# A change to a kernel

A Trainium2 kernel in raw Bass. Each change is traced through the code before it is run; then its result is given, and at the end why.

## The inputs

From the reference program:

~~~python
kernel_name = 'mk_gnn_ffn_d1_gnn_r8_df4d04'
~~~

The reference program's inputs, by name, type and shape:

~~~text
x: float32 [12500, 256]
src: int32 [200000]
dst: int32 [200000]
L0_gnn_W1: float32 [256, 256]
L0_gnn_b1: float32 [256]
L0_gnn_W2: float32 [256, 256]
L0_gnn_b2: float32 [256]
L0_gnn_W3: float32 [256, 256]
L0_gnn_b3: float32 [256]
L0_ffn_W_gat: float32 [256, 16]
L0_ffn_att_src: float32 [4, 4]
L0_ffn_att_dst: float32 [4, 4]
L0_ffn_b_gat: float32 [16]
L0_ffn_ln_gamma: float32 [16]
L0_ffn_ln_beta: float32 [16]
L0_ffn_W1: float32 [4, 256, 512]
L0_ffn_b1: float32 [4, 512]
L0_ffn_W2: float32 [4, 512, 256]
L0_ffn_b2: float32 [4, 256]
L0_ffn_edge_index: int32 [2, 131072]
~~~

## The kernel

This version passes the check below. Parts that the changes do not touch are left out, as marked.

~~~python
from contextlib import ExitStack
import concourse.bass as bass
from concourse import mybir
ALU = mybir.AluOpType
ACT = mybir.ActivationFunctionType
F32 = mybir.dt.float32
BF16 = mybir.dt.bfloat16
I32 = mybir.dt.int32
AX = mybir.AxisListType
P = 128
U = 16
SRC_BITS = 14
# ... lines 13 to 21 left out
        self.eng, self.sem, self.n = eng, sem, 0
# ... lines 23 to 26 left out
def build(nc, x, src, dst, gnn_w, gnn_b, w_gat, att_src, att_dst, b_gat, ln_gamma, ln_beta,
          ew1, eb1, ew2, eb2, edges2, out):
    N, D = x.shape
    NB = -(-N // P)
    TAIL = N - (NB - 1) * P
    KD = D // P
    NE, _, HID = ew1.shape
# ... lines 34 to 44 left out
    PAIRS = NB // 2
    assert 4 * LAPS * U + sum(LAST) == C1 and max(LAST) <= U and len(LAST) <= 4 and 0 < REST1 <= C1
# ... lines 47 to 52 left out
    key_dram = nc.dram_tensor("sorted_keys", (P * 2048,), I32).ap()
# ... lines 54 to 56 left out
    y_dram = nc.dram_tensor("expert_rows", (NB * P, NE, D), F32).ap()
    dst_dram = nc.dram_tensor("sorted_targets", (E1P // SEARCH, SEARCH), I32).ap()
    with ExitStack() as ctx:
# ... lines 60 to 62 left out
        def sem(name):
            s = nc.alloc_semaphore(name=name)
            phase_sems.append(s)
            return s
# ... lines 67 to 80 left out
        ones = sb("ones", [P, P])
        zeros = sb("zeros", [P, P])
        part = sb("partition_number", [P, 1])
        idx = [sb("idx1", [P, C1], I32), sb("idx2", [P, COLS2], I32)]
        keep1 = sb("keep_within_node", [P, C1])
        carry_from = sb("carry_from_partition", [P, P])
        fix_at = sb("row_of_leading_run", [P, 1], I32)
        take1 = sb("last_edge_of_gnn_node", [P, NB], I32)
        staged = sb("staged_indices", [P, 4, U], I32)
        unsorted_i = sb("unsorted_flag", [P, 1], I32)
        dinv = sb("dinv", [P, NB])
# ... lines 92 to 104 left out
        put_at = sb("first_edge_of_node", [P, NB], I32)
        take_at = sb("last_edge_of_node", [P, NB], I32)
        lonely = sb("node_without_edges", [P, NB])
        lead = sb("leading_run", [P, 4], I32)
# ... lines 109 to 112 left out
        gates = sb("gates", [P, NB, NE])
# ... lines 114 to 140 left out
        def make_hots(dve, rows, halves, lo16, hi16, s_made, s_free):
            lo, hi = hot_tiles(rows)
            dve.sem_inc(s_free, 2)
            with dve.Fori(0, halves // 2) as g:
                for a in range(2):
                    dve.wait_ge(s_free, g * 2 + (a + 1))
                    at = bass.ds(g * (2 * U) + a * U, U)
                    nc.vector.tensor_tensor(lo[a], iota_rep[0:rows],
                                            lo16[0:rows, at].unsqueeze(1).broadcast_to([rows, P, U]), ALU.is_equal)
                    nc.vector.tensor_tensor(hi[a], iota_rep[0:rows, 0:NB],
                                            hi16[0:rows, at].unsqueeze(1).broadcast_to([rows, NB, U]),
# ... lines 152 to 175 left out
        def partition_bits(link, pi, bits_i, bits, flips):
            link(nc.vector.tensor_copy(pi, part[:]))
# ... lines 178 to 184 left out
        def sort_keys(dve, link, keys, C, upper, bits, flips, t, s_turn, s_back, first=0):
# ... lines 186 to 188 left out
            for k in range(1, depth + 1):
                if k < depth:
                    lo = 2 if k == 1 else 1 << (k - 1)
                    hi = 4 if k == 1 else 3 << (k - 1)
                    mid = a.rearrange("p (g w) -> p g w", w=2 << k)[:, :, lo:hi]
                    link(nc.vector.tensor_scalar(mid, mid, -1.0, None, ALU.mult))
# ... lines 195 to 218 left out
        def sorted_in(keys, C):
            depth = C.bit_length() - 1
            return keys[sum(range(1, depth + 1)) + sum(j + 1 + depth for j in range(7)) & 1]
        def turn_keys(pe, keys, C, s_turn, s_back, first=0):
            depth = C.bit_length() - 1
            a, b = keys
            if sum(range(1, depth + 1)) % 2:
# ... lines 226 to 237 left out
        def exchange_parted(low, high, d, to, d_next):
            for t, op in enumerate((ALU.min, ALU.max)):
# ... lines 240 to 257 left out
        def sort_keys_parted(dve, link, whole, parts, turned_ps, C, low, bits, flips, t, s_turn, s_back):
# ... lines 259 to 261 left out
            def step(halves, d, d_next):
# ... lines 263 to 267 left out
            for k in range(1, depth + 1):
                d = 1 << (k - 1)
                if k == 1:
                    mid = whole.rearrange("p (g w) -> p g w", w=4)[:, :, 2:4]
                    link(nc.vector.tensor_scalar(mid, mid, -1.0, None, ALU.mult))
                elif k < depth:
                    for side in range(2):
                        mid = here[side].rearrange("p (g t r) -> p g t r", t=2, r=d)[:, :, 1 - side]
                        ins = nc.vector.tensor_scalar(mid, mid, -1.0, None, ALU.mult)
# ... lines 277 to 283 left out
                for j in range(k - 1, -1, -1):
                    d_next = 1 << (j - 1) if j else None if k == depth else 1 << k
                    step(parted_halves(whole, 1) if k == 1 else compact(1 << j), 1 << j, d_next)
                    yield
            for k in range(7):
                link(nc.vector.tensor_scalar(whole, whole, flips[:, k:k + 1], None, ALU.mult))
                for top in (k, depth - 1):
# ... lines 291 to 294 left out
                    for j in range(top, -1, -1):
                        d_next = 1 << (j - 1) if j else None
                        if j == top:
# ... lines 298 to 300 left out
                            step((low_here, higher), 1 << j, d_next)
                        else:
                            step(compact(1 << j), 1 << j, d_next)
# ... lines 304 to 310 left out
        class SecondGraph:
            def __init__(self):
                C = COLS2
                at = [P * U // 2, 0]
                def area(n, dt=F32, of=0):
                    home = (work[:], HG[:].rearrange("p b f -> p (b f)"))[of]
                    a = home[:, at[of]:at[of] + n]
                    at[of] += n
                    assert at[of] <= (2 * U * D, NB * GW)[of]
                    return a.bitcast(dt) if dt != F32 else a
                self.dst_i, self.src_i, self.tmp_i = area(C, I32), area(C, I32), area(C, I32)
# ... lines 322 to 327 left out
                self.column_at = at[1]
                self.column = area(C, F32, 1)
                self.pi, self.bits_i = area(1, I32), area(8, I32)
# ... lines 331 to 334 left out
                self.dump_at = at[0] - 2 * NB
# ... lines 336 to 342 left out
            def on_sync(self, sp):
                sp.dma_start(self.dst_i, edges2[1].rearrange("(p c) -> p c", p=P)).then_inc(self.s_in, 16)
                sp.dma_start(self.src_i, edges2[0].rearrange("(p c) -> p c", p=P)).then_inc(self.s_in, 16)
                sp.dma_start(first_dram[0:E2].rearrange("(p a b) f -> p a (b f)", p=P, a=32),
                             zeros[:].unsqueeze(1).broadcast_to([P, 32, P])).then_inc(self.s_z, 16)
                sp.dma_start(run_dram[E2:E2 + P], zeros[:, 0:RW]).then_inc(self.s_z, 16)
            def on_tensor(self, pe):
# ... lines 350 to 356 left out
                nc.tensor.matmul(ps[:, 6, 0:NB], ones[:], self.cnt, start=True, stop=True)
                nc.tensor.matmul(ps[:, 6, NB:2 * NB], lower[:], self.cnt, start=True, stop=True).then_inc(self.s_pre, 1)
            def on_vector(self, dve):
# ... lines 360 to 382 left out
                link(nc.vector.tensor_scalar(self.keys.bitcast(I32), src_i, KEY_BASE, None, ALU.bitwise_or))
# ... lines 384 to 388 left out
                for h in range(C // U):
                    yield
                    dve.wait_ge(self.s_used, h + 1)
                    at = slice(h * U, (h + 1) * U)
                    nc.vector.tensor_tensor(lo[h % 2], iota_ps.unsqueeze(2).broadcast_to([P, P, U]),
                                            lo16[:, at].unsqueeze(1).broadcast_to([P, P, U]), ALU.is_equal)
                    yield
                    nc.vector.tensor_tensor(hi[h % 2], iota_ps[:, 0:NB].unsqueeze(2).broadcast_to([P, NB, U]),
                                            hi16[:, at].unsqueeze(1).broadcast_to([P, NB, U]),
# ... lines 398 to 404 left out
                ki = self.keys.bitcast(I32)
# ... lines 406 to 430 left out
                nc.vector.tensor_scalar(tt0, firstf, -1.0, float(C - 1), ALU.add, ALU.min)
# ... lines 432 to 445 left out
                link(nc.vector.scalar_tensor_tensor(tt0, part[:], float(C), tt0, ALU.mult, ALU.add))
                nc.vector.tensor_copy(lead[:, 1:2], tt0)
                link(nc.vector.tensor_scalar(tt1, part[:], float(E2), None, ALU.add))
# ... lines 449 to 474 left out
        PER = NB // CHUNKS
        assert PER * CHUNKS == NB
        def moments(link, ready, sl=slice(0, NB)):
            st, m = stats[:, sl], mv[:, sl]
# ... lines 479 to 485 left out
        def order_and_normalise(src_ap, dst_ap):
            at = [P * U // 2]
            def area(n, dt=F32):
                a = work[:, at[0]:at[0] + n]
                at[0] += n
# ... lines 491 to 497 left out
            dst_i, tmp_i, column = area(C, I32), area(C, I32), area(C)
            rises = dst_f = tmp_i.bitcast(F32)
            keep = keep1[:]
            follow_i = area(1, I32)
            pi, bits_i = area(1, I32), area(8, I32)
# ... lines 503 to 508 left out
            assert at[0] <= second.dump_at
# ... lines 510 to 516 left out
            block_at = free[:, o:o + NB].bitcast(I32)
# ... lines 518 to 525 left out
            number = free[:, o:o + NB].bitcast(I32)
            assert o + NB <= NB * GW
            found = spare[:, 0:NB * SEARCH].bitcast(I32).rearrange("p (b s) -> p b s", s=SEARCH)
# ... lines 529 to 539 left out
            s_found = [ctx.enter_context(nc.semaphore(f"blocks_in{c}")) for c in range(CHUNKS)]
# ... lines 541 to 546 left out
            with nc.Block() as block:
# ... lines 548 to 563 left out
                def _(pool):
# ... lines 565 to 567 left out
                    nc.gpsimd.memset(ones[:], 1.0)
# ... lines 569 to 576 left out
                    nc.gpsimd.iota(part[:], pattern=[[0, 1]], base=0, channel_multiplier=1,
# ... lines 578 to 588 left out
                def _(dve):
# ... lines 590 to 595 left out
                    nc.vector.tensor_copy(iota_rep, iota[:].unsqueeze(2).broadcast_to([P, P, U]))
# ... lines 597 to 612 left out
                def _(pe):
                    pe.wait_ge(s_c, 1)
                    pe.wait_ge(s_all, 1)
                    nc.tensor.matmul(ps[:, 0, 0:1], ones[:], breaks, start=True, stop=True).then_inc(s_brk, 1)
# ... lines 617 to 620 left out
            with nc.Block() as block:
                @block.sync
                def _(sp):
                    def run():
                        sp.wait_ge(s_sorted, 1)
                        sp.dma_start(key_dram.rearrange("(p c) -> p c", p=P), sorted_in(keys, CK).bitcast(I32)).then_inc(s_kept, 16)
# ... lines 627 to 630 left out
                def _(dve):
                    def run():
# ... lines 633 to 636 left out
                        nc.vector.memset(keys[0].bitcast(I32)[:, C:CK], KEY_BASE | (1 << 2 * SRC_BITS) - 1)
                        link(nc.vector.tensor_scalar(keys[0].bitcast(I32)[:, 0:C], dst_i, KEY_BASE, None, ALU.bitwise_or))
# ... lines 639 to 652 left out
            with nc.Block() as block:
                @block.sync
                def _(sp):
# ... lines 656 to 658 left out
                    for j in range(2):
                        sp.dma_start(sums_dram[E1P + j * P:E1P + (j + 1) * P].rearrange("p (a f) -> p a f", f=P),
                                     zeros[:].unsqueeze(1).broadcast_to([P, D // P, P])).then_inc(s_z, 16)
                    for i in range(3):
                        sp.dma_start(gw_sb[:, i], gnn_w[i].rearrange("(k p) n -> p k n", p=P)).then_inc(s_w, 16)
                        sp.dma_start(gb_sb[:, i], gnn_b[i].rearrange("(a n) -> a n", a=1).broadcast_to([P, D])).then_inc(s_w, 16)
                    sp.dma_start(wg_sb[:, :, 0:HE], w_gat.rearrange("(k p) n -> p k n", p=P)).then_inc(s_w, 16)
                    for i, v in enumerate((att_src.rearrange("h e -> (h e)"), att_dst.rearrange("h e -> (h e)"),
                                           b_gat, ln_gamma, ln_beta)):
                        sp.dma_start(row16[:, i], v.rearrange("(a n) -> a n", a=1).broadcast_to([P, HE])).then_inc(s_w, 16)
                    sp.dma_start(eb1_sb[:].rearrange("p (e k) -> p e k", e=NE), eb1.rearrange("e (k p) -> p e k", p=P), allow_slow_non_contiguous=True).then_inc(s_w, 16)
                    for c in range(CHUNKS):
                        end = (c + 1) * PER
                        for s, mine in zip(s_t0, (by_dve, by_act)):
                            sp.wait_ge(s, sum(b < end for b in mine))
                        at = slice(c * PER * P, (c + 1) * PER * P)
                        sp.dma_start(table[at].rearrange("(b p) f -> p b f", p=P),
# ... lines 676 to 680 left out
                def _(pool):
                    pool.wait_ge(s_put, 16)
                    pool.wait_ge(s_blk, 1)
                    for c in range(CHUNKS):
                        for b in range(bounds[c], bounds[c + 1]):
                            nc.gpsimd.indirect_dma_start(
                                out=found[:, b], out_offset=None, in_=dst_dram,
                                in_offset=bass.IndirectOffsetOnAxis(ap=block_at[:, b:b + 1], axis=0)).then_inc(s_found[c], 16)
                @block.vector
                def _(dve):
                    link = Chain(dve, s_d3)
                    sampled = dst_i.rearrange("p (j s) -> p j s", s=SEARCH)[:, :, 0]
                    nc.vector.memset(lo16[:, SAMPLES:PADDED], float(NO_DST))
                    nc.vector.memset(hi16[:, SAMPLES:PADDED], float(NO_DST))
                    nc.vector.memset(blocks[:, NB:NB + 1], float(E1P // SEARCH))
# ... lines 696 to 714 left out
                    for c in range(CHUNKS):
                        sl, new = tiles_of(c), slice(bounds[c], bounds[c + 1])
# ... lines 717 to 721 left out
                        moments(link, s_ag, sl)
                        dve.wait_ge(s_found[c], 16 * n)
                        link(nc.vector.tensor_tensor(less[:, 0:n], found[:, new], number[:, new].unsqueeze(2).broadcast_to([P, n, SEARCH]),
                                                     ALU.is_lt))
# ... lines 726 to 728 left out
                        link(nc.vector.reciprocal(rstd[:, sl], rstd[:, sl]))
                        dve.wait_ge(s_innn, c + 1)
                        link(nc.vector.tensor_tensor(t[:, sl], ps[:, 7, P + c * PER:P + (c + 1) * PER], inside[:, sl], ALU.subtract))
                        link(nc.vector.scalar_tensor_tensor(cnt[:, sl], apart[:, sl], float(SEARCH), t[:, sl], ALU.mult, ALU.add))
                        dve.sem_inc(s_cc, 1)
                        dve.wait_ge(s_sq, c + 1)
                        link(nc.vector.reciprocal(dinv[:, sl], dinv[:, sl]))
                        link(nc.vector.tensor_tensor(rstd[:, sl], rstd[:, sl], dinv[:, sl], ALU.mult))
                        link(nc.vector.scalar_tensor_tensor(shift[:, sl], mv[:, sl, 0], -1.0, rstd[:, sl], ALU.mult, ALU.mult))
# ... lines 738 to 742 left out
                    nc.vector.tensor_copy(heads, dst_f[:, 0:1].broadcast_to([P, P]))
# ... lines 744 to 753 left out
                    nc.vector.tensor_scalar(tt0, firstf, -1.0, float(C - 1), ALU.add, ALU.min)
# ... lines 755 to 765 left out
                    link(nc.vector.scalar_tensor_tensor(tt0, part[:], float(C), tt0, ALU.mult, ALU.add))
                    link(nc.vector.tensor_scalar(tt1, part[:], float(E1P + P), None, ALU.add))
# ... lines 768 to 771 left out
                    link(nc.vector.scalar_tensor_tensor(begin, blocks[:, 0:NB], float(SEARCH), inside[:, 0:NB], ALU.mult, ALU.add))
                    link(nc.vector.tensor_scalar(has, cnt, 1.0, None, ALU.min))
                    link(nc.vector.tensor_tensor(t, begin, cnt, ALU.add))
                    link(nc.vector.tensor_scalar(t, t, -float(E1P + 1), None, ALU.add))
                    link(nc.vector.tensor_tensor(t, t, has, ALU.mult))
                    link(nc.vector.tensor_scalar(t, t, float(E1P), None, ALU.add))
                    link(nc.vector.tensor_copy(take1[:], t))
                @block.tensor
                def _(pe):
                    count_hots(pe, P, HALVES, ps[:, 5, 0:NB], s_hot, s_free, s_cnt)
                    pe.wait_ge(s_cc, 1)
                    nc.tensor.matmul(ps[:, 6, 0:NB], ones[:], cnt, start=True, stop=True)
# ... lines 784 to 798 left out
                def _(act):
                    act.dma_start(dst_dram.rearrange("(p j) s -> p (j s)", p=P), dst_i).then_inc(s_put, 16)
                    for c in range(CHUNKS):
                        sl = tiles_of(c)
                        act.wait_ge(s_ag, c + 1)
                        nc.scalar.activation(rstd[:, sl], mv[:, sl, 1], ACT.Sqrt, bias=eps[:, 0:1]).then_inc(s_sqr, 1)
                        act.wait_ge(s_cc, c + 2)
                        nc.scalar.activation(dinv[:, sl], cnt[:, sl], ACT.Sqrt, bias=ones[:, 0:1]).then_inc(s_sq, 1)
# ... lines 807 to 826 left out
        folded = gates[:].rearrange("p b e -> p (b e)")[:, 0:2 * KD * HE].rearrange("p (w k e) -> p w k e", w=2, k=KD)
# ... lines 828 to 838 left out
        s_sums = [ctx.enter_context(nc.semaphore(f"node_sums_in{r}")) for r in range(4)]
        s_fixout = ctx.enter_context(nc.semaphore("gnn_fix_rows_out"))
        def layer(l, s_stored=None):
# ... lines 842 to 866 left out
            tails = [(4 * LAPS + j, j, LAPS, size, 4 * LAPS * U + sum(LAST[:j])) for j, size in enumerate(LAST)]
            groups = lambda size: -(-size // 4)
            copies = 4 * 4 * LAPS + sum(groups(size) for size in LAST)
            row_base = [l * 16 * (U * LAPS + sum(t[3] for t in tails if t[1] == r)) for r in range(4)]
# ... lines 871 to 873 left out
            def on_scalar(act):
                act.sem_inc(s_free, FREE)
                def put(m, r):
                    nc.scalar.copy(staged[:, r], idx[0][:, bass.ds(m * U, U)]).then_inc(s_stg, 1)
# ... lines 878 to 935 left out
                def keep(n, r):
                    act.wait_ge(s_u, n + 5)
                    for a in range(2):
                        b = n * 2 + a
                        ins = nc.scalar.activation(acc[:, bass.ds(b * D, D)], ust[:, r, a], ACT.Copy,
                                                   scale=dinv[:, bass.ds(b, 1)])
                    ins.then_inc(s_a, 1)
                skewed(act, PAIRS, (0, turned), (4, activate), (5, keep), period=4)
            def on_gpsimd(pool):
# ... lines 945 to 947 left out
                def gather(m, r):
# ... lines 949 to 952 left out
                    for k in range(U):
                        nc.gpsimd.indirect_dma_start(
                            out=rows_in[r][:, k], out_offset=None, in_=table,
                            in_offset=bass.IndirectOffsetOnAxis(ap=staged[:, r, k:k + 1], axis=0),
# ... lines 957 to 960 left out
                for m, r, uses, size, c in tails:
                    pool.wait_ge(s_c, m * U + (U + 1))
                    for k in range(size):
                        nc.gpsimd.indirect_dma_start(
                            out=rows_in[r][:, k], out_offset=None, in_=table,
                            in_offset=bass.IndirectOffsetOnAxis(ap=idx[0][:, c + k:c + k + 1], axis=0),
# ... lines 967 to 970 left out
                nc.gpsimd.indirect_dma_start(
                    out=sums_dram, out_offset=bass.IndirectOffsetOnAxis(ap=fix_at[:, 0:1], axis=0),
                    in_=run_fixed, in_offset=None, compute_op=ALU.add).then_inc(s_fixout, 16)
                pool.wait_ge(s_fixout, 16 * (l + 1))
                for n in range(PAIRS):
                    if n >= 4:
                        pool.wait_ge(s_sums[n % 4], node_base[n % 4] + 32 * (n // 4))
                    for b in (2 * n, 2 * n + 1):
                        nc.gpsimd.indirect_dma_start(
                            out=acc[:, b * D:(b + 1) * D], out_offset=None, in_=sums_dram,
                            in_offset=bass.IndirectOffsetOnAxis(ap=take1[:, b:b + 1], axis=0)).then_inc(s_sums[n % 4], 16)
                if last:
                    for n in range(PAIRS):
                        pool.wait_ge(s_hc, n + 3)
                        for b in (2 * n, 2 * n + 1):
                            nc.gpsimd.indirect_dma_start(
                                out=first_dram, out_offset=bass.IndirectOffsetOnAxis(ap=put_at[:, b:b + 1], axis=0),
                                in_=HG[:, b, CH:GW], in_offset=None).then_inc(s_put, 16)
# ... lines 989 to 1052 left out
            def on_vector(dve):
                if last:
                    link = Chain(dve, s_lk)
                    for w in range(2):
                        link(nc.vector.tensor_tensor(folded[:, w], wg_sb[:, :, 0:HE],
                                                     row16[:, w].unsqueeze(1).broadcast_to([P, KD, HE]), ALU.mult))
# ... lines 1059 to 1084 left out
                if last:
# ... lines 1086 to 1095 left out
                    def bias(n):
# ... lines 1097 to 1099 left out
                        for a in range(2):
                            ins = nc.vector.scalar_tensor_tensor(ust[:, n % 4, a], ps[:, 2 + n % 2, a * D:(a + 1) * D],
                                                                 dinv[:, n * 2 + a:n * 2 + a + 1], gb_sb[:, l],
# ... lines 1103 to 1135 left out
                def add(n, r):
# ... lines 1137 to 1139 left out
                    nc.vector.tensor_tensor(flat2(zst[:, r]), acc[:, bass.ds(n * 2 * D, 2 * D)], flat2(selfs[:, r]),
                                            ALU.add).then_inc(s_z, 1)
                def bias(n, r):
                    dve.wait_ge(s_y, n + 5)
                    dve.wait_ge(s_a, n + 1)
                    for a in range(2):
                        ins = nc.vector.scalar_tensor_tensor(ust[:, r, a], ps[:, 4 + r, a * D:(a + 1) * D],
                                                             dinv[:, bass.ds(n * 2 + a, 1)], gb_sb[:, l],
# ... lines 1148 to 1151 left out
            def on_sync(sp):
# ... lines 1153 to 1156 left out
                def out_chunk(slot, size, c, done):
                    hold(sp, s_free, done)
                    sp.dma_start(sums_rows[:, bass.ds(c, size)], sums_out[slot][:, 0:size]).then_inc(s_out[slot], 16)
# ... lines 1160 to 1199 left out
                def own(n, r):
                    if not (isinstance(n, int) and n < 4):
                        hold(sp, s_z, n - 3)
                    sp.dma_start(selfs[:, r], table[bass.ds(n * 2 * P, 2 * P)].rearrange("(a p) f -> p a f", p=P)).then_inc(s_self[r], 16)
                def store(n, r):
                    hold(sp, s_a, n + 5)
                    sp.dma_start(table[bass.ds(n * 2 * P, 2 * P)].rearrange("(a p) f -> p a f", p=P),
                                 acc[:, bass.ds(n * 2 * D, 2 * D)].rearrange("p (a f) -> p a f", a=2)).then_inc(s_o, 16)
# ... lines 1208 to 1213 left out
        after = layer(1, first[5])
# ... lines 1215 to 1247 left out
        starts = [sum(PARTS[:i]) for i in range(NC)]
        assert sum(PARTS) == COLS2
        turns = [(NC + 1 - r) // 2 for r in range(2)]
        at = [0]
        def area(*shape):
# ... lines 1253 to 1255 left out
            a = acc[:, at[0]:at[0] + n]
            at[0] += n
# ... lines 1258 to 1264 left out
        at[0] += NH * CC
        pw = ps[:, 6:8].rearrange("p w (h c) -> p w h c", h=NH)
        xs = area(HE, CC)
        scanned = at[0]
        run = area(2, CC, RW)
        y0 = at[0]
        yst = area(4, 2, D)
        tails = area(3, CH)
        ends_m, ends_s = area(P + 1), area(P + 1)
        ends_e, ends_x, ends_t = area(2, P), area(P), area(P)
        fix, fixed = stats_flat[:, 0:RW], stats_flat[:, RW:2 * RW]
        fix_m, fix_e = area(NH), area(2, NH)
        fix_t = area(2, CH)
        x1t = area(2, 2, D)
# ... lines 1279 to 1288 stand in the diff
        o = SLOTS * 2 * D
        ring_y = [acc[:, o + j * slot:o + (j + 1) * slot] for j in range(2)]
        ring_y += [work[:, j * slot:(j + 1) * slot] for j in range(4)]
        free = onehot[:].rearrange("p a u m -> p (a u m)")
        ring_y += [free[:, j * slot:(j + 1) * slot] for j in range(2)]
        ring_y.append(acc[:, y0:y0 + slot])
        ring_y = [v.rearrange("p (a e f) -> p a e f", a=2, e=NE) for v in ring_y]
        o += 2 * slot
        small = acc[:, o:o + 2 * NB * HE].rearrange("p (a b e) -> p a b e", a=2, b=NB)
        o += 2 * NB * HE
        diags = [gw_sb[:].rearrange("p l k n -> p (l k n)")[:, 0:2 * NE * P], acc[:, o:o + 2 * NE * P]]
        diags = [v.rearrange("p (a e n) -> p a e n", a=2, e=NE) for v in diags]
        o += 2 * NE * P
# ... lines 1302 to 1307 stand in the diff
        node_rows = acc[:, scanned:scanned + NB * RW].rearrange("p (b f) -> p b f", f=RW)
        o = scanned + NB * RW
        sums = acc[:, o:o + NB * CH].rearrange("p (b f) -> p b f", f=CH)
        o += NB * CH
        u16 = acc[:, o:o + NB * HE].rearrange("p (b e) -> p b e", b=NB)
        assert o + NB * HE <= y0
        first_rows = run.rearrange("p a b c -> p (a b c)")[:, 0:COLS2 * NH].rearrange("p (c f) -> p c f", f=NH)
        first_lead = fix
        o = NE * KH * D + NE * D
        xt = work[:, o:o + 2 * 2 * D].rearrange("p (r a k n) -> p r a k n", r=2, a=2, k=KD)
        o += 2 * 2 * D
        hid = work[:, o:o + 2 * KH * 2 * P].rearrange("p (r k n) -> p r k n", r=2, k=KH)
        assert o + 2 * KH * 2 * P <= 2 * U * D
        s_lead = sem("lead_rows_in")
        PART = CC // 4
        s_rows = [[sem(f"edge_rows_in{r}_{j}") for j in range(4)] for r in range(2)]
        rows_due = lambda i, j: 16 * sum(max(0, min(PART, PARTS[k] - j * PART)) for k in range(i % 2, i + 1, 2))
        s_took, s_first, s_ade = sem("edge_rows_used"), sem("first_scores_in"), sem("target_scores_spread")
        s_sc, s_exp, s_run = sem("scores"), sem("exps"), sem("chunk_done")
        s_out = [sem(f"chunk_out{r}") for r in range(2)]
        s_top, s_fixrow, s_fixput = sem("tops_copied"), sem("fix_rows_in"), sem("fix_rows_out")
        s_node = [sem(f"node_rows_in{q}") for q in range(len(SPANS))]
# ... lines 1330 to 1335 stand in the diff
        s_gates, s_diag, s_mix = sem("gates_ready"), sem("diagonals_made"), sem("pair_mixed")
        s_tail, s_tailt, s_ende, s_endt, s_fixd, s_fixe, s_fixo = (sem(c) for c in (
            "tails_ready", "tails_turned", "ends_scores", "ends_exps", "ends_turned", "fix_scores", "fix_exps"))
        s_end2, s_fixed = sem("ends_to_turn"), sem("fix_done")
        s_c = sem("edge_chain")
        s_xt = [sem(f"xn_t_in{r}") for r in range(2)]
        s_yo = [sem(f"y_out{r}") for r in range(4)]
        s_up, s_gl, s_dn, s_yc = (sem(c) for c in ("up_done", "gelu_done", "down_done", "expert_stored"))
        LAG = 6
        scan_at, exps_at, keep_at = {}, {}, {}
        for i in range(NC - 2):
            g = LAG * (i + 1)
# ... lines 1348 to 1354 left out
        with nc.Block() as block:
            @block.gpsimd
            def _(pool):
# ... lines 1358 to 1360 left out
                nc.gpsimd.indirect_dma_start(
                    out=first_lead, out_offset=None, in_=gat_table,
                    in_offset=bass.IndirectOffsetOnAxis(ap=lead[:, 0:1], axis=0)).then_inc(s_lead, 16)
                for i in range(NC):
                    if i >= 2:
                        pool.wait_ge(s_took, i - 1)
                    for c in range(PARTS[i]):
                        nc.gpsimd.indirect_dma_start(
                            out=rows[:, i % 2, c], out_offset=None, in_=gat_table,
                            in_offset=bass.IndirectOffsetOnAxis(ap=idx[1][:, starts[i] + c:starts[i] + c + 1], axis=0),
                        ).then_inc(s_rows[i % 2][c // PART], 16)
                for r in range(2):
                    pool.wait_ge(s_out[r], 16 * turns[r])
                nc.gpsimd.indirect_dma_start(
                    out=fix, out_offset=None, in_=run_dram,
                    in_offset=bass.IndirectOffsetOnAxis(ap=lead[:, 1:2], axis=0)).then_inc(s_fixrow, 16)
                pool.wait_ge(s_fixed, 1)
                nc.gpsimd.indirect_dma_start(
                    out=run_dram, out_offset=bass.IndirectOffsetOnAxis(ap=lead[:, 2:3], axis=0),
                    in_=fixed, in_offset=None).then_inc(s_fixput, 16)
                pool.wait_ge(s_fixput, 16)
                for b in range(NB):
# ... lines 1383 to 1388 stand in the diff
            def _(sp):
                on_sync(sp)
                def load(g):
                    sp.dma_start(xt[:, g % 2].rearrange("p a k n -> p a (k n)"),
                                 xnt_dram[g * 2:g * 2 + 2].rearrange("a p f -> p a f")).then_inc(s_xt[g % 2], 16)
                def load_x1(g):
                    sp.dma_start(x1t[:, g % 2], x1_dram[g * 2 * P:(g * 2 + 2) * P].rearrange("(a p) f -> p a f", p=P)).then_inc(s_x1[g % 2], 16)
                def load_rows(g):
                    r = g % SLOTS
                    sp.dma_start(ring_y[r], y_dram[g * 2 * P:(g * 2 + 2) * P].rearrange("(a p) e f -> p a e f", p=P)).then_inc(s_yin[r], 16)
                load(0)
                for x in range(NE):
                    sp.dma_start(w1[:, x], ew1[x].rearrange("(k p) n -> p k n", p=P)).then_inc(s_ew[x], 16)
                    sp.dma_start(w2[:, x], ew2[x].rearrange("(k p) n -> p k n", p=P)).then_inc(s_ew[x], 16)
                    if x == 0:
                        sp.dma_start(b2.rearrange("p e n -> p (e n)"), eb2.rearrange("(a e) n -> a (e n)", a=1).broadcast_to([P, NE * D])).then_inc(s_b2, 16)
                load_x1(0)
                load(1)
                for g in range(PAIRS):
                    for x in range(NE):
# ... lines 1409 to 1414 left out
                        sp.dma_start(y_dram[g * 2 * P:(g * 2 + 2) * P, x].rearrange("(a p) f -> p a f", p=P),
                                     yst[:, x]).then_inc(s_yo[x], 16)
                        if (g, x) == (PAIRS - 1, 0):
                            sp.wait_ge(s_run, NC)
                            load_rows(0)
                            load_rows(1)
                for x in range(NE):
                    sp.wait_ge(s_yo[x], 16 * PAIRS)
                for g in range(2, SLOTS):
                    load_rows(g)
                for g in range(PAIRS):
                    r = g % SLOTS
                    sp.wait_ge(s_step, steps_until[g + 1])
                    if g < PAIRS - 1:
                        sp.dma_start(out[g * 2 * P:(g * 2 + 2) * P].rearrange("(a p) f -> p a f", p=P),
                                     ring_x[:, r]).then_inc(s_rout[r], 16)
# ... lines 1431 to 1437 stand in the diff
                    sp.wait_ge(s_rout[r], 16 * ((PAIRS - 1 - r) // SLOTS + 1 + (r == (PAIRS - 1) % SLOTS)))
            @block.tensor
            def _(pe):
                on_tensor(pe)
                def down(g, x):
                    pe.wait_ge(s_gl, g * NE + (x + 3))
                    pe.wait_ge(s_yc, g * NE + (x + 1))
                    for a in range(2):
                        to = ps[:, 4 + x % 2, a * D:(a + 1) * D]
                        for m in range(KH):
                            mm = nc.tensor.matmul(to, hid[:, x % 2, m, a * P:(a + 1) * P], w2[:, x, m],
# ... lines 1449 to 1472 left out
                        for j in range(3):
                            mm = nc.tensor.transpose(ps[0:CH, 6, j * P:(j + 1) * P], tails[:, j], ident[:])
                        mm.then_inc(s_tailt, 1)
                def turn_ends(x):
                    if x == 0:
                        pe.wait_ge(s_end2, 1)
                        nc.tensor.transpose(ps[:, 7, 0:CH], ends_s[0:CH, 0:P], ident[0:CH, 0:CH])
                        nc.tensor.transpose(ps[:, 7, CH:2 * CH], ends_m[0:CH, 0:P], ident[0:CH, 0:CH]).then_inc(s_fixd, 1)
                body(PAIRS - 3, 0, (PAIRS - 3) // 2 + 1)
                body(PAIRS - 2, 1, (PAIRS - 3) // 2 + 1, turn_tails)
                body(PAIRS - 1, 0, (PAIRS - 1) // 2 + 1, turn_ends)
# ... lines 1484 to 1490 stand in the diff
                        for x in range(NE):
                            mm = nc.tensor.matmul(ps[:, k % 4, a * D:(a + 1) * D], diags[k % 2][:, a, x], ring_y[r][:, a, x],
                                                  start=(x == 0), stop=(x == NE - 1), skip_group_check=True)
                    mm.then_inc(s_mix, 1)
            @block.scalar
            def _(act):
                on_scalar(act)
                act.sem_inc(s_gl, 2)
                def pair(g, between):
                    for x in range(NE):
                        act.wait_ge(s_up, g * NE + x + 1)
# ... lines 1502 to 1541 left out
                def node_exps(q):
                    sl = slice(2 * SPANS[q][0], 2 * SPANS[q][1])
                    act.wait_ge(s_e, q + 1)
                    nc.scalar.activation(both[:, :, sl], both[:, :, sl], ACT.Exp).then_inc(s_ee, 1)
                def node_std(q):
                    sl = slice(2 * SPANS[q][0], 2 * SPANS[q][1])
                    act.wait_ge(s_rv, 2 * q + 1)
                    nc.scalar.activation(rstd[:, sl], mv[:, sl, 0], ACT.Sqrt, bias=eps[:, 0:1], scale=1.0 / HE).then_inc(s_rs, 1)
                def gate_exps(q):
                    sl = slice(2 * SPANS[q][0], 2 * SPANS[q][1])
                    act.wait_ge(s_rv, 2 * q + 2)
                    nc.scalar.activation(gates[:, sl], u16[:, sl, 2 * NE:3 * NE], ACT.Exp).then_inc(s_re, 1)
                def diagonals(g):
                    k = g // 2
                    act.wait_ge(s_gates, group_of(g) + 1)
                    if k >= 2:
                        act.wait_ge(s_mix, k - 1)
                    for a in range(2):
                        for x in range(NE):
                            ins = nc.scalar.activation(diags[k % 2][:, a, x], ident[:], ACT.Copy,
                                                       scale=gates[:, g * 2 + a, x:x + 1])
                    ins.then_inc(s_diag, 1)
                node_exps(0)
                node_std(0)
                gate_exps(0)
                for g in range(PAIRS):
                    if g % 2:
# ... lines 1569 to 1575 stand in the diff
            def _(dve):
                on_vector(dve)
                link = Chain(dve, s_c)
                dve.wait_ge(s_x1out, 16 * PAIRS)
                dve.wait_ge(s_b2, 16)
                dve.sem_inc(s_yc, 2)
                def pair(g, between):
                    for x in range(NE):
                        n = g * NE + x
                        if g >= 1:
                            dve.wait_ge(s_yo[x], 16 * g)
                        if x == 0:
                            dve.wait_ge(s_x1[g % 2], 16 * (g // 2 + 1))
                        link(nc.vector.tensor_tensor(yst[:, x], x1t[:, g % 2], b2[:, x].unsqueeze(1).broadcast_to([P, 2, D]), ALU.add))
# ... lines 1590 to 1599 left out
                def chunk(i):
# ... lines 1601 to 1619 left out
                    link(nc.vector.tensor_tensor(ze, top[:, :, 0:n], reset2[:, cols].unsqueeze(1).broadcast_to([P, NH, n]), ALU.add))
# ... lines 1621 to 1623 left out
                    for j in range(NH):
                        if j == NH // 2:
                            yield
                        ins = nc.vector.tensor_tensor(xe[:, j * NE:(j + 1) * NE], h[:, :, j * NE:(j + 1) * NE].rearrange("p c e -> p e c"),
                                                      pk[:, j].unsqueeze(1).broadcast_to([P, NE, n]), ALU.mult)
# ... lines 1629 to 1659 left out
                def ends_of_partitions():
# ... lines 1661 to 1664 left out
                    nc.vector.tensor_copy(tails[:, 1, 0:HE].rearrange("p (h e) -> p h e", e=NE),
                                          tail[:, CH:RW].unsqueeze(2).broadcast_to([P, NH, NE]))
                    link(nc.vector.tensor_scalar(tails[:, 2], ones[:, 0:CH], lead_f[:, 0:1], None, ALU.mult))
# ... lines 1668 to 1684 left out
                def fix_rows():
# ... lines 1686 to 1689 left out
                    nc.vector.tensor_tensor(fix_e[:, 0], fix[:, CH:RW], fix_m, ALU.subtract)
                    link(nc.vector.tensor_tensor(fix_e[:, 1], c_m, fix_m, ALU.subtract))
                    dve.sem_inc(s_fixe, 1)
                    nc.vector.tensor_copy(fixed[:, CH:RW], fix_m)
                    dve.wait_ge(s_fixo, 1)
                    for w, v in enumerate((fix[:, 0:CH], c_s)):
                        nc.vector.tensor_tensor(fix_t[:, w, 0:HE].rearrange("p (h e) -> p h e", e=NE),
                                                v[:, 0:HE].rearrange("p (h e) -> p h e", e=NE),
                                                fix_e[:, w].unsqueeze(2).broadcast_to([P, NH, NE]), ALU.mult)
                        link(nc.vector.tensor_tensor(fix_t[:, w, HE:CH], v[:, HE:CH], fix_e[:, w], ALU.mult))
                    link(nc.vector.tensor_tensor(fixed[:, 0:CH], fix_t[:, 0], fix_t[:, 1], ALU.add))
# ... lines 1701 to 1706 stand in the diff
                    g0, g1 = SPANS[q]
                    sl, n = slice(2 * g0, 2 * g1), 2 * (g1 - g0)
                    rows_q, em, tp, ow, sm, gt = node_rows[:, sl], emx[:, sl], tops[:, sl], own[:, sl], sums[:, sl], gates[:, sl]
                    a16, t16, u16_q, m, rs = small[:, 0, sl], small[:, 1, sl], u16[:, sl], mv[:, sl], rstd[:, sl]
                    over = lambda v: v.broadcast_to([P, n, HE])
                    row = lambda i: over(row16[:, i].unsqueeze(1))
                    dve.wait_ge(s_node[q], 16 * n)
                    link(nc.vector.tensor_tensor(em, rows_q[:, :, CH:RW], lonely[:, sl].unsqueeze(2).broadcast_to([P, n, NH]), ALU.add))
                    link(nc.vector.tensor_tensor(tp, em, ow, ALU.max))
                    nc.vector.tensor_tensor(both[:, 0, sl], em, tp, ALU.subtract)
                    link(nc.vector.tensor_tensor(both[:, 1, sl], ow, tp, ALU.subtract))
# ... lines 1718 to 1720 left out
                    for j in range(NH):
                        heads = slice(j * NE, (j + 1) * NE)
                        nc.vector.tensor_tensor(sm[:, :, heads], rows_q[:, :, heads],
                                                both[:, 0, sl, j:j + 1].broadcast_to([P, n, NE]), ALU.mult)
                        nc.vector.tensor_tensor(a16[:, :, heads], HG[:, sl, heads],
                                                both[:, 1, sl, j:j + 1].broadcast_to([P, n, NE]), ALU.mult)
                    link(nc.vector.tensor_tensor(sm[:, :, HE:CH], rows_q[:, :, HE:CH], both[:, 0, sl], ALU.mult))
                    yield
                    nc.vector.tensor_tensor(sm[:, :, 0:HE], sm[:, :, 0:HE], a16, ALU.add)
                    link(nc.vector.tensor_tensor(sm[:, :, HE:CH], sm[:, :, HE:CH], both[:, 1, sl], ALU.add))
# ... lines 1731 to 1733 left out
                    for j in range(NH):
                        link(nc.vector.tensor_tensor(a16[:, :, j * NE:(j + 1) * NE], sm[:, :, j * NE:(j + 1) * NE],
                                                     em[:, :, j:j + 1].broadcast_to([P, n, NE]), ALU.mult))
# ... lines 1737 to 1747 left out
                    link(nc.vector.tensor_tensor(t16, a16, over(rs.unsqueeze(2)), ALU.mult))
# ... lines 1749 to 1751 left out
                    link(nc.vector.tensor_reduce(gt, t16.rearrange("p b (h e) -> p b e h", e=NE), AX.X, ALU.add))
                    link(nc.vector.tensor_scalar(gt, gt, 1.0 / NH, None, ALU.mult))
                    wins, beat, ex = u16_q[:, :, 0:NE], u16_q[:, :, NE:NE + 1], u16_q[:, :, 2 * NE:3 * NE]
                    link(nc.vector.memset(u16_q, 0.0))
                    for lo in range(NE):
                        yield
                        for hi in range(lo + 1, NE):
                            link(nc.vector.tensor_tensor(beat, gt[:, :, lo:lo + 1], gt[:, :, hi:hi + 1], ALU.is_ge))
                            link(nc.vector.tensor_tensor(wins[:, :, lo:lo + 1], wins[:, :, lo:lo + 1], beat, ALU.add))
                            link(nc.vector.tensor_tensor(beat, gt[:, :, lo:lo + 1], gt[:, :, hi:hi + 1], ALU.is_lt))
                            link(nc.vector.tensor_tensor(wins[:, :, hi:hi + 1], wins[:, :, hi:hi + 1], beat, ALU.add))
                    link(nc.vector.tensor_reduce(m[:, :, 1], gt, AX.X, ALU.max))
                    link(nc.vector.tensor_tensor(ex, gt, m[:, :, 1:2].broadcast_to([P, n, NE]), ALU.subtract))
                    dve.sem_inc(s_rv, 1)
                    yield
                    dve.wait_ge(s_re, q + 1)
                    link(nc.vector.scalar_tensor_tensor(ex, wins, float(NE - 2), gt, ALU.is_ge, ALU.mult))
# ... lines 1769 to 1774 stand in the diff
                    pass
                for g in range(PAIRS):
                    r = g % SLOTS
                    q = group_of(g)
                    if g % 2:
# ... lines 1780 to 1796 stand in the diff
                        at = g - AHEAD[q]
                        last_turn = g == SPANS[q + 1][0] - 1
                        for _ in range(12 if last_turn else ROUTE_STEPS[at] if at < len(ROUTE_STEPS) else 0):
                            next(groups[q + 1], None)
        end_phase()
INS = ["x", "src", "dst", "L0_gnn_W1", "L0_gnn_b1", "L0_gnn_W2", "L0_gnn_b2", "L0_gnn_W3", "L0_gnn_b3",
       "L0_ffn_W_gat", "L0_ffn_att_src", "L0_ffn_att_dst", "L0_ffn_b_gat", "L0_ffn_ln_gamma", "L0_ffn_ln_beta",
       "L0_ffn_W1", "L0_ffn_b1", "L0_ffn_W2", "L0_ffn_b2", "L0_ffn_edge_index"]
def kernel(**inputs):
    import numpy as np
    import concourse.bacc as bacc
    from concourse.bass_utils import run_bass_kernel_spmd
# ... lines 1809 to 1821 left out
~~~

## The check

Each version is built for the chip and then run in the instruction-level simulator with its race detector on. The run must end, and the outputs must be finite and agree with the reference within bounds. A version can fail by a data race, a semaphore race, a deadlock, NaN or inf, wrong values, a read of memory that it has not written, or a refusal by the build. The simulator fills memory that was never written with NaN and refuses most reads of bytes that still belong to an earlier tile.

## Change 1, to the kernel above

~~~diff
--- before.py
+++ after.py
@@ -1279,10 +1279,13 @@
         assert at[0] <= NB * D
         SLOTS = 9
         SPANS = ((0, 6), (6, 17), (17, 32), (32, PAIRS))
-        AHEAD = (0, 8, 23)
-        ROUTE_STEPS = (1, 2, 2, 2, 2, 2, 1)
-        steps_until = [0] + [s0 + 8 * (g % 2 == 0) + (g % 2) for g, s0 in enumerate(
-            [8 * ((g + 1) // 2) + g // 2 for g in range(PAIRS)])]
+        AHEAD = (0, 5, 11)
+        ROUTE_STEPS = (3, 3, 3, 3)
+        chosen_rows = lambda g: g % 2 == 0 and g >= 14
+        terms = lambda g: 2 if chosen_rows(g) else NE
+        whole_rows_due = lambda g: 16 * sum(not chosen_rows(k) for k in range(g % SLOTS, g + 1, SLOTS))
+        chosen_number = lambda g: sum(chosen_rows(k) for k in range(g))
+        steps_until = [sum(1 if k % 2 else 2 * terms(k) for k in range(g)) for g in range(PAIRS + 1)]
         group_of = lambda g: sum(g >= g1 for _, g1 in SPANS)
         slot = 2 * NE * D
         ring_x = acc[:, 0:SLOTS * 2 * D].rearrange("p (s a f) -> p s a f", s=SLOTS, a=2)
@@ -1302,6 +1305,7 @@
         both = acc[:, o:o + 2 * NB * NH].rearrange("p (w b h) -> p w b h", w=2, b=NB)
         o += 2 * NB * NH
         tops = acc[:, o:o + NB * NH].rearrange("p (b h) -> p b h", h=NH)
+        row_at, row_gate = tops.bitcast(I32)[:, :, 0:2], tops[:, :, 2:4]
         o += NB * NH
         own = acc[:, o:o + NB * NH].rearrange("p (b h) -> p b h", h=NH)
         assert o + NB * NH <= scanned and len(ring_y) == SLOTS and 2 * NE * P <= 3 * KD * D
@@ -1330,6 +1334,7 @@
         s_e, s_ee = sem("node_scores"), sem("node_exps")
         s_rs, s_re, s_rv = sem("route_std"), sem("route_exp"), sem("route_var")
         s_yin = [sem(f"y_in{r}") for r in range(SLOTS)]
+        s_chosen = [sem(f"chosen_rows_in{r}") for r in range(5)]
         s_x1 = [sem(f"x1_in{r}") for r in range(2)]
         s_rout = [sem(f"rows_out{r}") for r in range(SLOTS)]
         s_step = sem("expert_added")
@@ -1383,6 +1388,18 @@
                     nc.gpsimd.indirect_dma_start(
                         out=node_rows[:, b], out_offset=None, in_=run_dram,
                         in_offset=bass.IndirectOffsetOnAxis(ap=take_at[:, b:b + 1], axis=0)).then_inc(s_node[group_of(b // 2)], 16)
+                for x in range(NE):
+                    pool.wait_ge(s_yo[x], 16 * PAIRS)
+                for g in range(PAIRS):
+                    if chosen_rows(g):
+                        r = g % SLOTS
+                        pool.wait_ge(s_gates, group_of(g) + 1)
+                        pool.wait_ge(s_rout[r], 16 * (g // SLOTS))
+                        for a in range(2):
+                            for j in range(2):
+                                nc.gpsimd.indirect_dma_start(
+                                    out=ring_y[r][:, a, j], out_offset=None, in_=y_dram.rearrange("n e f -> (n e) f"),
+                                    in_offset=bass.IndirectOffsetOnAxis(ap=row_at[:, g * 2 + a, j:j + 1], axis=0)).then_inc(s_chosen[chosen_number(g) % 5], 16)
                 for q, (g0, g1) in enumerate(SPANS):
                     pool.wait_ge(s_node[q], 32 * (g1 - g0))
             @block.sync
@@ -1431,7 +1448,7 @@
                     else:
                         sp.dma_start(out[g * 2 * P:g * 2 * P + P], ring_x[:, r, 0]).then_inc(s_rout[r], 16)
                         sp.dma_start(out[g * 2 * P + P:N], ring_x[0:TAIL, r, 1]).then_inc(s_rout[r], 16)
-                    if g >= 1 and g + SLOTS - 1 < PAIRS:
+                    if g >= 1 and g + SLOTS - 1 < PAIRS and not chosen_rows(g + SLOTS - 1):
                         sp.wait_ge(s_rout[(g - 1) % SLOTS], 16 * ((g - 1) // SLOTS + 1))
                         load_rows(g + SLOTS - 1)
                 for r in range(SLOTS):
@@ -1484,7 +1501,7 @@
                 for g in range(1, PAIRS, 2):
                     k, r = g // 2, g % SLOTS
                     pe.wait_ge(s_diag, k + 1)
-                    pe.wait_ge(s_yin[r], 16 * (g // SLOTS + 1))
+                    pe.wait_ge(s_yin[r], whole_rows_due(g))
                     if k >= 4:
                         pe.wait_ge(s_step, steps_until[g - 8 + 1])
                     for a in range(2):
@@ -1569,7 +1586,7 @@
                         diagonals(g)
                     q = group_of(g) + 1
                     if q < len(SPANS):
-                        for step, at in ((node_exps, 0), (node_std, 2), (gate_exps, 5)):
+                        for step, at in ((node_exps, 0), (node_std, 1), (gate_exps, 3)):
                             if g == min(AHEAD[q - 1] + at, SPANS[q][0] - 1):
                                 step(q)
             @block.vector
@@ -1701,6 +1718,10 @@
                     dve.sem_inc(s_fixed, 1)
                 for g in range(PAIRS):
                     pair(g, between)
+                first_row = dinv[:, 0:NB]
+                link(nc.vector.tensor_tensor_scan(first_row, ones[:, 0:NB], ones[:, 0:NB], 0.0, ALU.add, ALU.max))
+                link(nc.vector.tensor_scalar(first_row, first_row, float(P * NE), -float(P * NE), ALU.mult, ALU.add))
+                link(nc.vector.scalar_tensor_tensor(first_row, part[:].broadcast_to([P, NB]), float(NE), first_row, ALU.mult, ALU.add))
                 link(nc.vector.tensor_tensor(own, HG[:, :, HE:CH], ad, ALU.add))
                 link(nc.vector.scalar_tensor_tensor(own, own, 0.2, own, ALU.mult, ALU.max))
                 def route(q):
@@ -1769,6 +1790,22 @@
                     link(nc.vector.tensor_reduce(m[:, :, 0], ex, AX.X, ALU.add))
                     link(nc.vector.reciprocal(rs, m[:, :, 0]))
                     link(nc.vector.tensor_tensor(gt, ex, rs.unsqueeze(2).broadcast_to([P, n, NE]), ALU.mult))
+                    if any(chosen_rows(g) for g in range(g0, g1)):
+                        lost = lambda x: wins[:, :, x:x + 1]
+                        gate = lambda x: gt[:, :, x:x + 1]
+                        link(nc.vector.tensor_scalar(wins, wins, float(NE - 2), None, ALU.is_lt))
+                        link(nc.vector.scalar_tensor_tensor(ex[:, :, 0:1], lost(1), 1.0, lost(0), ALU.add, ALU.mult))
+                        link(nc.vector.scalar_tensor_tensor(ex[:, :, 1:2], lost(2), 1.0, lost(3), ALU.add, ALU.mult))
+                        link(nc.vector.tensor_scalar(ex[:, :, 1:2], ex[:, :, 1:2], -1.0, float(NE - 1), ALU.mult, ALU.add))
+                        link(nc.vector.tensor_tensor(ex[:, :, 0:2], ex[:, :, 0:2],
+                                                     first_row[:, sl].unsqueeze(2).broadcast_to([P, n, 2]), ALU.add))
+                        link(nc.vector.tensor_copy(row_at[:, sl], ex[:, :, 0:2]))
+                        for j, (near, mid, far) in enumerate(((0, 1, 2), (3, 2, 1))):
+                            of = row_gate[:, sl, j:j + 1]
+                            link(nc.vector.tensor_tensor(of, lost(mid), gate(far), ALU.mult))
+                            link(nc.vector.tensor_tensor(of, of, gate(mid), ALU.add))
+                            link(nc.vector.tensor_tensor(of, of, lost(near), ALU.mult))
+                            link(nc.vector.tensor_tensor(of, of, gate(near), ALU.add))
                     dve.sem_inc(s_gates, 1)
                 groups = [route(q) for q in range(len(SPANS))]
                 for _ in groups[0]:
@@ -1780,17 +1817,21 @@
                         dve.wait_ge(s_mix, g // 2 + 1)
                         nc.vector.tensor_copy(flat2(ring_x[:, r]), ps[:, g // 2 % 4]).then_inc(s_step, 1)
                     else:
-                        dve.wait_ge(s_yin[r], 16 * (g // SLOTS + 1))
+                        if chosen_rows(g):
+                            dve.wait_ge(s_chosen[chosen_number(g) % 5], 64 * (chosen_number(g) // 5 + 1))
+                        else:
+                            dve.wait_ge(s_yin[r], whole_rows_due(g))
                         n = steps_until[g]
-                        for x in range(NE):
+                        share = row_gate if chosen_rows(g) else gates
+                        for x in range(terms(g)):
                             for a in range(2):
                                 if x > 0:
                                     dve.wait_ge(s_step, n - 1)
                                     nc.vector.scalar_tensor_tensor(
-                                        ring_x[:, r, a], ring_y[r][:, a, x], gates[:, g * 2 + a, x:x + 1], ring_x[:, r, a],
+                                        ring_x[:, r, a], ring_y[r][:, a, x], share[:, g * 2 + a, x:x + 1], ring_x[:, r, a],
                                         ALU.mult, ALU.add).then_inc(s_step, 1)
                                 else:
-                                    nc.vector.tensor_scalar(ring_x[:, r, a], ring_y[r][:, a, x], gates[:, g * 2 + a, x:x + 1], None,
+                                    nc.vector.tensor_scalar(ring_x[:, r, a], ring_y[r][:, a, x], share[:, g * 2 + a, x:x + 1], None,
                                                             ALU.mult).then_inc(s_step, 1)
                                 n += 1
                     if q + 1 < len(SPANS) and g >= AHEAD[q]:
~~~

### Trace

1. Hunks in order.
 - Constants: `AHEAD` (0,8,23)→(0,5,11), `ROUTE_STEPS` to four 3s, new lambdas, `steps_until` rebuilt.
 - `row_at`, `row_gate`: views of `tops` in `acc`, columns 0:2 (int32) and 2:4.
 - Five new semaphores `s_chosen`.
 - Pool: gathers of two expert rows per node from `y_dram` into `ring_y[r][:, a, 0:2]`.
 - Sync: no whole-row load for chosen pairs.
 - Tensor: the `s_yin` target becomes `whole_rows_due(g)`.
 - Scalar: offsets of node_exps, node_std, gate_exps go from 0,2,5 to 0,1,3.
 - Vector: `first_row` in `dinv`; row index and gate arithmetic in `route`; the `s_chosen` wait, two terms, `share`.

2. `steps_until`. Old: 8 for an even pair, 1 for an odd one. New: `2 * terms(k)` for even, 1 for odd, which is 8 below 14 and 4 from 14 on (NE = 4, as the triples (0,1,2),(3,2,1) imply). The vector loop increments `s_step` 2·terms(g) times. For x=1, a=0, n is n0+2 and the wait is n0+1, covering x=0, a=0. The counts agree.

3. `whole_rows_due`. Slot 5 receives pairs 5, 14, 23. Pair 14 is chosen and not loaded, so pair 23 waits for 32: the loads of 5 and 23. Sync loads 0..8 at first, then g+8 unless chosen. This matches.

4. Is slot reuse safe for chosen pairs? For g=14, pool waits `s_rout[5]` ≥ 16·(14//9) = 16, the output of pair 5. That output follows the vector copy of pair 5, which follows its mix, so both `ring_y[5]` and `ring_x[5]` are free. For g=18: slot 0, wait 32, outputs of pairs 0 and 9. Closed by `pool.wait_ge(s_rout[r], 16 * (g // SLOTS))`.

5. Can increments of two chosen pairs mix on one `s_chosen`? Numbers n and n+5 are pairs g and g+10. Pool's wait for g+10 needs the output of pair g+1, which needs `steps_until[g+2]`, reached only after vector passed its `s_chosen` wait for g. Four gathers give 64 per use, the amount the vector waits for. The Trainium skill asks for the full increments before the data counts as landed, and that holds here.

6. Is `y_dram` written before the gathers? Pool waits `s_yo[x]` ≥ 16·PAIRS for every x. Index: `first_row` is scanned as max(1+state, 1) = 1, 2, ..., then 512b, then +4p. Flattened "(n e)" for n = 128b+p gives 512b+4p+e. This is right and exact in fp32. `ones` and `part` are filled in the first block. `dinv` served the GNN layers; the rewrite follows all expert pairs on the vector queue, each linked to scalar's gelu work through tensor.

7. Selection arithmetic. With total-order wins, exactly two experts have wins ≥ 2. `(lost1+1)*lost0` yields 0, 1 or 2; `3-(lost2+1)*lost3` yields 3, 2 or 1. Lost {0,1} gives 2 and 3; lost {2,3} gives 0 and 1. The gates follow the same nesting, with zero gates for lost experts. `tops` columns are overwritten only at the end of `route(q)`, for that group's `sl`, and every step is linked before `sem_inc(s_gates, 1)`. No wrong value appears here.

8. Scheduling of the groups on vector. `group_of` gives 0 for g=0..5, 1 for 6..16, 2 for 17..31. Vector drives `groups[q + 1]` when `g >= AHEAD[q]`.
 - Group 1: g=0..3, 3 steps each, and 12 more at g=5.
 - Group 2: from g=6 with at=1: 3 steps at 6, 7, 8, then 12 at g=16.
 - Group 3: from g=17 with at=6, beyond `ROUTE_STEPS`, so 0 steps until 12 at g=31.

9. Does scalar issue the matching steps? Its code sets `q = group_of(g) + 1` and runs a step only if `g == min(AHEAD[q - 1] + at, SPANS[q][0] - 1)`, an equality.
 - q=1 occurs at g=0..5: targets min(0,5)=0, 1, 3. All are hit.
 - q=2 occurs only at g=6..16: targets min(5,16)=5, 6, 8. At g=5, q is 1 and the targets are 0, 1, 3. `node_exps(2)` is never issued.
 - q=3 occurs only at g=17..31: targets 11, 12, 14. At those g, q is 2 with targets 5, 6, 8. None of node_exps(3), node_std(3), gate_exps(3) is issued.
 The old values gave 8, 10, 13 inside 6..16 and 23, 25, 28 inside 17..31, so all were hit. The vector side uses `>=` and tolerates the earlier start; the scalar side does not.

10. What waits on the missing steps? The vector's wait on `s_ee` lies in left-out lines. Printed: `dve.wait_ge(s_re, q + 1)`. `s_re` is incremented only by `gate_exps`, issued for q = 0, 1, 2 at most, so it ends at 3. `route(3)` needs 4, and nothing else supplies it. If the twelve calls at g=31 stopped short of that wait, `s_gates` would still not reach 4, and scalar's `diagonals(33)` as well as pool's gathers for pair 32 wait for 4.

11. Is there an earlier stop? In group 2, scalar at g=6 issues `node_std(2)`, which waits `s_rv` ≥ 5. The missing `node_exps(2)` is the only producer of the third `s_ee` increment. If vector waits for it inside `route(2)`, vector stops around g=6 or 7 and scalar stops in `node_std(2)`. Either way the kernel does not end.

12. Weighing. The new gathers, counts and arithmetic hold. The fault is the pair `AHEAD = (0, 5, 11)` against scalar's equality test: steps of groups 2 and 3 are skipped when the program is emitted, on every schedule. The stop comes before late pairs could show wrong data. Forecast: a hang.

Verdict before the run: it deadlocks (chance of passing: 3 in 100).

### Result

The version deadlocked.

~~~text
DeadlockException: Deadlock detected!
simulate(): machine quiescent with 18 timeline(s) still parked — deadlock:
  core 0 I-18598: parked on SemWait { wait: SyncWait { sync_type: semaphore, id: 188, ant_name: Some("rows_out7"), wait_mode: sem_ge_imm, wait_value: Some(16), wait_reg: None }, receive_overhead_ns: 8 }
  core 0 I-19896: parked on SemWait { wait: SyncWait { sync_type: semaphore, id: 190, ant_name: Some("expert_added"), wait_mode: sem_ge_imm, wait_value: Some(36), wait_reg: None }, receive_overhead_ns: 0 }
  core 0 I-21051: parked on SemWait { wait: SyncWait { sync_type: semaphore, id: 192, ant_name: Some("diagonals_made"), wait_mode: sem_ge_imm, wait_value: Some(4), wait_reg: None }, receive_overhead_ns: 12 }
  core 0 I-23320: parked on SemWait { wait: SyncWait { sync_type: semaphore, id: 164, ant_name: Some("route_var"), wait_mode: sem_ge_imm, wait_value: Some(5), wait_reg: None }, receive_overhead_ns: 8 }
  core 0 I-29895: parked on SemWait { wait: SyncWait { sync_type: semaphore, id: 151, ant_name: Some("node_exps"), wait_mode: sem_ge_imm, wait_value: Some(3), wait_reg: None }, receive_overhead_ns: 7 }
[cut]
~~~

## Trying a fix

Step 11 found this: vector is parked on `node_exps` ≥ 3 and scalar in `node_std(2)` on `route_var` ≥ 5. Tensor's `diagonals_made` ≥ 4, sync's `expert_added` ≥ 36 and pool's `rows_out7` ≥ 16 follow. The message is cut after five waits.

~~~diff
--- before.py
+++ after.py
@@ -1280,5 +1280,5 @@
         SLOTS = 9
         SPANS = ((0, 6), (6, 17), (17, 32), (32, PAIRS))
-        AHEAD = (0, 5, 11)
+        AHEAD = (0, 6, 17)
         ROUTE_STEPS = (3, 3, 3, 3)
         chosen_rows = lambda g: g % 2 == 0 and g >= 14
~~~

Scalar's targets become 6, 7, 9 for group 2 and 17, 18, 20 for group 3, all inside the ranges where those groups are driven. Vector takes three steps at offsets 0 to 3, so `node_std` and `gate_exps` find at least as many steps done as before the change: 6 against 5, 12 against 11. The starts stay earlier than 8 and 23. The remaining risk is the gathers, which the deadlock hid: their counts, slot reuse and left-out readers of `tops` or `dinv`. Chance of passing: 85 in 100.

The patched version passed the check.

The run confirms that the kernel deadlocks no longer and that the gathers, counts and selection pass the check (the patched version was not run on a chip). The patch cures the fault: one line mends groups 2 and 3, and group 1 was sound. It gives up the values 5 and 11, but no start that the vector loop could make, since that loop drives group 2 from pair 6 and group 3 from pair 17.

## Why change 1 failed

The deciding rule comes from the code: scalar's test is an equality, and it emits nothing for a target outside the range of g that its group is offered. Before the change, `AHEAD = (0, 8, 23)` protected these lines, with targets 8, 10, 13 and 23, 25, 28 inside 6..16 and 17..31. The missing increment is absent from the program, so a chip would hang too (not run).

The trace in hindsight. Step 9 decided it, and step 11 named the two waits at the root: vector's lacks a producer, and scalar's has one that vector would reach later. Step 3's list of slot 5 is incomplete: pairs 32 and 41 also fall there. Since `whole_rows_due(23)` counts only pairs up to 23, the target of 32 for pair 23 stands.

Step 11 left "around g=6 or 7" open. The first run fixes it at 6, because pair 7 was never mixed and sync still waited for 36. That vector waits for the third `node_exps` increment rested on left-out lines, and the message confirms it.

The first run never reached the skipped steps of group 3. The patched version does not have that fault, and it keeps the gathers and selection of steps 4 to 7.

To carry over. When a change moves the constants of a schedule that emits steps by `g == target` within a per-group range of g, compute each target for every group and check that it falls inside that group's range; a consumer that tests `g >= ...` can tolerate an early start that the equality silently drops.
